# A change to a kernel

A Trainium2 kernel in raw Bass. Each change is traced through the code before it is run; then its result is given, and at the end why.

## The inputs

From the reference program:

~~~python
kernel_name = 'mk_flamingo_gated_d1_seqx_r8_8a1ce5'
~~~

The reference program's inputs, by name, type and shape:

~~~text
x: float32 [128, 64, 128]
ctx_1024: float32 [128, 64, 128]
g_xattn: float32 [1]
g_ffn: float32 [1]
L0_xattn_Wq: float32 [128, 128]
L0_xattn_Wk: float32 [128, 128]
L0_xattn_Wv: float32 [128, 128]
L0_xattn_Wp: float32 [128, 128]
L0_xattn_bp: float32 [128]
L0_ffn_gate_kernel: float32 [128, 8]
L0_ffn_w0_kernel: float32 [8, 128, 256]
L0_ffn_w1_kernel: float32 [8, 128, 256]
L0_ffn_wo_kernel: float32 [8, 256, 128]
~~~

## The kernel

This version passes the check below. Parts that the changes do not touch are left out, as marked.

~~~python
from contextlib import ExitStack
import concourse.bass as bass
from concourse import mybir
F32 = mybir.dt.float32
BF16 = mybir.dt.bfloat16
F32R = mybir.dt.float32r
U32 = mybir.dt.uint32
ALU = mybir.AluOpType
ACT = mybir.ActivationFunctionType
AX_X = mybir.AxisListType.X
P = 128
NB, S, D = 128, 64, 128
H, DH = 16, 8
NT = NB * S // P
PAIRS = H // 2
E, HID = 8, 256
ET = 2 * P
CAP = NT * P + ET
SPARE = E
ZROWS = E * CAP + SPARE * ET
ROW = D + 2
NET = 2 * NT * P // ET + E
NOWHERE = 2 * NT * P
EPS = 1e-5
SCALE = float(DH) ** -0.5
# ... lines 26 to 29 left out
class Tile:
    def __init__(self, unroll, turn, k):
        self.unroll, self.turn, self.k = unroll, turn, k
        self.val = k if turn is None else unroll * turn + k
    @property
    def lap(self):
        return self.k // self.unroll + (0 if self.turn is None else self.turn)
    def buf(self, n):
        return self.k % n
    def __add__(self, n):
        return Tile(self.unroll, self.turn, self.k + n)
class Pipeline:
    def __init__(self, tiles, behind, ahead, unroll, steady):
        self.tiles, self.unroll, self.steady = tiles, unroll, steady
        self.first, self.last = -ahead, tiles - 1 + behind
        self.turns = (tiles - ahead - steady) // unroll
    def at(self, step, off):
        turn, u = step
        if turn is None:
            return Tile(self.unroll, None, u + off) if 0 <= u + off < self.tiles else None
        return Tile(self.unroll, turn, self.steady + u + off)
    def run(self, eng, body):
        for t in range(self.first, self.steady):
            body((None, t))
        with eng.Fori(0, self.turns) as turn:
            for u in range(self.unroll):
# ... lines 56 to 62 stand in the diff
def wait_for(eng, sem, t, back=0, per=1, part=None):
    v = per * (t.val - back) + (per if part is None else part + 1)
    if isinstance(v, int) and v <= 0:
        return
    eng.wait_ge(sem, v)
def wait_slot(eng, sems, t, per, back=0):
    v = per * (t.lap + 1 - back // t.unroll)
    if isinstance(v, int) and v <= 0:
        return
    eng.wait_ge(sems[t.buf(t.unroll)], v)
def carry(eng):
    eng.nop(nofuse=True)
def flamingo_block(nc, A, out):
    with ExitStack() as ctx:
        def sb(name, shape, dt=F32):
            return ctx.enter_context(nc.sbuf_tensor(name, shape, dt))
        def ps(name, banks=1):
            return ctx.enter_context(nc.psum_tensor(name, [P, banks, 512] if banks > 1 else [P, 512], F32))
        def sem(name):
# ... lines 82 to 87 stand in the diff
        wT = sb("wT", [P, 4, D])
# ... lines 89 to 91 left out
        gcol = sb("gcol", [P, 2])
# ... lines 93 to 107 stand in the diff
        kvr = sb("kvr", [P, 2, 2 * D])
# ... lines 109 to 115 left out
        on = sb("on", [P, 2, D])
        oT = sb("oT", [P, 2, D])
        zp = sb("zp", [P, 4, 2, ROW])
# ... lines 119 to 137 stand in the diff
        psH = [ps("psH0", 2), ps("psH1", 2)]
        psX = ps("psX")
        psK = ps("psK")
        psO = ps("psO")
        psG = ps("psG")
        weights_in, experts_in, tiles_in = sem("weights_in"), sem("experts_in"), sem("tiles_in")
# ... lines 144 to 164 stand in the diff
        ntf = sb("ntf", [P, E])
# ... lines 166 to 184 left out
        count_ps, table_step, filled, e_const = sem("count_ps"), sem("table_step"), sem("filled"), sem("e_const")
# ... lines 186 to 189 left out
        lists, results = A["lists"], A["results"]
        x_d = A["x"].rearrange("b s d -> (b s) d").rearrange("(t p) d -> p t d", p=P)
        c_d = A["ctx_1024"].rearrange("b s d -> (b s) d").rearrange("(t p) d -> p t d", p=P)
        o_d = out.rearrange("b s d -> (b s) d").rearrange("(t p) d -> p t d", p=P)
        def one(ap, t):
            return ap[:, t.val, :] if isinstance(t.val, int) else ap[:, bass.ds(t.val, 1), :].squeeze(1)
# ... lines 196 to 207 left out
        with nc.Block() as block:
            @block.sync
            def _(sp):
                def load(t):
# ... lines 212 to 231 stand in the diff
                    sp.dma_start(wo[:, e, :, :], A["L0_ffn_wo_kernel"][e].rearrange("(k h) d -> h k d", k=2)).then_inc(experts_in, 16)
                sp.wait_ge(e_const, 5)
# ... lines 234 to 256 left out
                def combine_step(s):
                    if t := COMBINE.at(s, 0):
                        wait_for(sp, total_done, t, back=4)
                        carry(sp)
                        sp.dma_start(yy[:, t.buf(4), :, :, :].rearrange("p i j d -> p i (j d)"),
                                     r_d[:, bass.ds(t.val, 1), :, :].squeeze(1)).then_inc(y_in[t.buf(4)], 16)
                COMBINE.run(sp, combine_step)
            @block.tensor
# ... lines 265 to 270 stand in the diff
                pe.wait_ge(wT_sb, 2)
# ... lines 272 to 277 stand in the diff
                            if h == 0:
# ... lines 279 to 281 left out
                            for b in range(2):
                                for g in (2 * h, 2 * h + 1):
                                    r, c = slice(32 * g, 32 * g + 32), slice(b * S, (b + 1) * S)
                                    last = pe.matmul(psH[h][c, g % 2, 0:256], qT[r, t.buf(2), c], kmask[r, t.buf(2), :, c],
                                                     start=True, stop=False, skip_group_check=True)
                            last.then_inc(s_ps, 1)
                    def shift(h):
                        if t := ATTENTION.at(s, 1):
                            wait_for(pe, mx_done, t, per=2, part=h)
                            for g in (2 * h, 2 * h + 1):
                                last = pe.matmul(psH[h][:, g % 2, 0:256], minus[:, :],
# ... lines 293 to 295 left out
                    def turn(h):
                        if t := ATTENTION.at(s, 1):
                            wait_for(pe, exp_done, t, per=2, part=h)
                            for n in range(4):
                                o = 256 + n % 2 * P
                                last = pe.transpose(psH[h][:, n // 2, o:o + P], ex[:, t.buf(2), h, n * P:(n + 1) * P], ident[:, :])
                            last.then_inc(p_ps, 1)
# ... lines 303 to 309 stand in the diff
                            for b in range(2):
                                o = n % 4 * P + b * S
# ... lines 312 to 364 stand in the diff
                def experts_step(s):
                    if t := EXPERTS.at(s, 2):
                        wait_slot(pe, z_in, t, 16)
                        wait_for(pe, ez_sb, t, back=2)
                        for h in range(2):
                            last = pe.transpose(psZ[t.buf(2)][:, h * P:(h + 1) * P], zin[:, t.buf(8), h, 0:D], ident[:, :])
# ... lines 371 to 392 left out
            def _(act):
# ... lines 394 to 405 left out
                act.wait_ge(zero_ready, 3)
                def attention_step(s):
                    def exponentials(h):
# ... lines 409 to 426 stand in the diff
                        for b in range(2):
                            for c in range(2):
                                src = kvr[b * S:(b + 1) * S, t.buf(2), D:2 * D] \
# ... lines 430 to 436 stand in the diff
                        wait_for(act, xc_ps, t)
                        wait_for(act, kv_ps, t, back=2)
                        nc.scalar.copy(xcT[:, t.buf(2), :], psX[:, 0:2 * P]).then_inc(xc_sb, 1)
# ... lines 440 to 444 left out
                    if t := ATTENTION.at(s, -1):
                        wait_for(act, z_ps, t)
                        wait_for(act, lg_ps, t, back=2)
                        nc.scalar.copy(zTs[:, t.buf(2), :], psG[:, P:2 * P]).then_inc(z_sb, 1)
                    if t := ATTENTION.at(s, 3):
                        wait_for(act, q_ps, t)
# ... lines 451 to 459 stand in the diff
                    pad_list(act, e)
                def experts_step(s):
# ... lines 462 to 465 left out
                    if t := EXPERTS.at(s, 0):
                        wait_for(act, y_ps, t)
                        wait_slot(act, y_out, t, 32, back=8)
                        for h in range(2):
                            last = nc.scalar.activation(ys[:, t.buf(8), h, :], psY[t.buf(2)][:, h * D:(h + 1) * D], ACT.Copy,
                                                        scale=zin[:, t.buf(8), h, D + 1:D + 2])
                        last.then_inc(y_sb, 1)
                EXPERTS.run(act, experts_step)
                def combine_step(s):
                    if t := COMBINE.at(s, 0):
                        wait_for(act, total_done, t)
                        act.dma_start(o_c[:, bass.ds(t.val, 1), :, :].squeeze(1), xr_c[:, bass.ds(t.val, 1), :, :].squeeze(1)).then_inc(out_done, 16)
                COMBINE.run(act, combine_step)
                act.wait_ge(out_done, 16 * (NT // CHUNK))
# ... lines 480 to 497 stand in the diff
                            wait_for(dve, s_ps, t, per=2, part=h)
                            wait_for(dve, shift_ps, t, back=1, per=2, part=h)
# ... lines 500 to 507 stand in the diff
                        kv = psK[:, 0:2 * D].rearrange("p (a f) -> p a f", a=2)
                        cs = cosT[:, :].unsqueeze(1).broadcast_to([P, 2, D])
                        nc.vector.tensor_tensor(ropA[:, t.buf(2), :].rearrange("p (a f) -> p a f", a=2), kv, cs, ALU.mult)
                        swapped = psK[:, 0:2 * D].rearrange("p (a f o) -> p a f o", a=2, o=2)[:, :, :, ::-1]
                        sn = sinT[:, :].rearrange("p (f o) -> p f o", o=2).unsqueeze(1).broadcast_to([P, 2, D // 2, 2])
                        nc.vector.tensor_tensor(ropB[:, t.buf(2), :].rearrange("p (a f o) -> p a f o", a=2, o=2),
# ... lines 514 to 528 stand in the diff
                        o = psO[:, 0:PAIRS * VW].rearrange("p (h w) -> p h w", w=DH + 1)
                        nc.vector.reciprocal(rden[:, :], o[:, :, DH]).then_inc(rden_done, 1)
                        wait_for(dve, rden_done, t)
                        nc.vector.tensor_tensor(on[:, t.buf(2), :].rearrange("p (h w) -> p h w", w=DH), o[:, :, 0:DH],
                                                rden[:, :].unsqueeze(2).broadcast_to([P, H, DH]), ALU.mult).then_inc(on_done, 1)
                    if t := ATTENTION.at(s, 2):
                        wait_for(dve, kT_ps, t)
# ... lines 536 to 584 stand in the diff
                        nc.vector.max(top[:, t.buf(4), :], psG[:, 256:256 + E]).then_inc(top_done, 1)
# ... lines 586 to 608 stand in the diff
                dve.wait_ge(table_step, 1)
                nc.vector.tensor_tensor(padrow[:, :], cnt[:, :], base[:, :], ALU.add).then_inc(table_step, 1)
# ... lines 611 to 630 left out
                dve.wait_ge(table_step, 11)
# ... lines 632 to 637 stand in the diff
                        wait_for(dve, b_ps, t, back=2)
                        nc.vector.tensor_copy(wcur[:, t.buf(2), :, :], w01[:, bass.ds(e, 1), :, :].squeeze(1)).then_inc(w_done, 1)
# ... lines 640 to 658 left out
            def _(pool):
                nc.gpsimd.memset(ident[:, :], 0.0).then_inc(ident_ready, 1)
                pool.wait_ge(ident_ready, 1)
# ... lines 662 to 668 stand in the diff
                pool.wait_ge(bias_ready, 1)
                nc.gpsimd.iota(iot[:, :], pattern=[[1, E]], base=0, channel_multiplier=0,
                               allow_small_or_imprecise_dtypes=True).then_inc(route_ready, 1)
# ... lines 672 to 684 left out
                nc.gpsimd.iota(pad[:, :, D:D + 1].bitcast(U32), pattern=[[0, 2], [0, 1]], base=NOWHERE, channel_multiplier=0).then_inc(e_const, 1)
                def attention_step(s):
# ... lines 687 to 739 stand in the diff
                        wait_for(pool, y_sb, t)
                        carry(pool)
# ... lines 742 to 758 left out
def kernel(**inputs):
# ... lines 760 to 765 left out
    for name, a in [(n, inputs[n]) for n in _INS] + list(shape_constants().items()):
        a = _np.ascontiguousarray(a)
        arrays[f"in_{name}_dram"] = a
        args[name] = nc.dram_tensor(f"in_{name}_dram", a.shape, _mybir.dt.from_np(a.dtype), kind="ExternalInput").ap()
    args["lists"] = nc.dram_tensor("lists", (ZROWS, ROW), F32, kind="Internal").ap()
    args["results"] = nc.dram_tensor("results", (2 * NT * P, D), F32, kind="Internal").ap()
# ... lines 772 to 775 left out
~~~

## The check

Each version is built for the chip and then run in the instruction-level simulator with its race detector on. The run must end, and the outputs must be finite and agree with the reference within bounds. A version can fail by a data race, a semaphore race, a deadlock, NaN or inf, wrong values, a read of memory that it has not written, or a refusal by the build. The simulator fills memory that was never written with NaN and refuses most reads of bytes that still belong to an earlier tile.

## Change 1, to the kernel above

~~~diff
--- before.py
+++ after.py
@@ -56,7 +56,7 @@
                 body((turn, u))
         for t in range(self.steady + self.unroll * self.turns, self.last + 1):
             body((None, t))
-ATTENTION = Pipeline(NT, behind=4, ahead=4, unroll=4, steady=9)
+ATTENTION = Pipeline(NT, behind=5, ahead=3, unroll=4, steady=9)
 EXPERTS = Pipeline(NET, behind=1, ahead=2, unroll=8, steady=10)
 CHUNK = 4
 COMBINE = Pipeline(NT // CHUNK, behind=0, ahead=0, unroll=4, steady=4)
@@ -82,6 +82,9 @@
             return ctx.enter_context(nc.semaphore(name))
         xres = sb("xres", [P, NT, D])
         cring = sb("cring", [P, 4, D])
+        xring = sb("xring", [P, 4, D])
+        xb = sb("xb", [P, 4, D])
+        x1r = sb("x1r", [P, 4, D])
         ident = sb("ident", [P, P])
         minus = sb("minus", [P, P], F32R)
         wnat = sb("wnat", [P, 4, D])
@@ -93,15 +96,18 @@
         tg = sb("tg", [P, 2])
         bp = sb("bp", [P, D])
         bpg = sb("bpg", [P, D])
-        mhalf = sb("mhalf", [P, 2])
-        gatew = sb("gatew", [P, D])
+        mhalf = sb("mhalf", [P, 4])
+        gatew = sb("gatew", [P, E])
+        gatec = sb("gatec", [P, E])
+        mean_of = sb("mean_of", [P, P])
+        wst, wmv = sb("wst", [P, 6]), sb("wmv", [P, 2])
         w01 = sb("w01", [P, E, 2, HID])
         wo = sb("wo", [P, E, 2, D])
         st1, st2 = sb("st1", [P, 2, 6]), sb("st2", [P, 2, 6])
-        mv1, mv2 = sb("mv1", [P, 4, 2]), sb("mv2", [P, 2, 2])
-        ve1, ve2 = sb("ve1", [P, 4]), sb("ve2", [P, 2, 1])
-        rs1, rs2 = sb("rs1", [P, 4]), sb("rs2", [P, 2, 1])
-        xn = sb("xn", [P, 2, D])
+        mv = sb("mv", [P, 2, 4, 2])
+        ve = sb("ve", [P, 2, 4])
+        rs = sb("rs", [P, 2, 4])
+        nmr = sb("nmr", [P, 2, 2])
         xcT = sb("xcT", [P, 2, 2 * D])
         ropA = sb("ropA", [P, 2, 2 * D])
         ropB = sb("ropB", [P, 2, 2 * D])
@@ -119,19 +125,19 @@
         zTs = sb("zTs", [P, 2, D])
         top = sb("top", [P, 4, 8])
         idx = sb("idx", [P, 4, 8], U32)
-        idf = sb("idf", [P, 2, 2, 2])
-        gap = sb("gap", [P, 2, 2])
-        egap = sb("egap", [P, 2, 2])
-        den2 = sb("den2", [P, 2])
-        rden2 = sb("rden2", [P, 2])
+        idf = sb("idf", [P, 4, 2])
+        gap = sb("gap", [P, 4])
+        gaps = sb("gaps", [P, 4])
+        egap = sb("egap", [P, 4])
+        den2 = sb("den2", [P, 4])
         iot = sb("iot", [P, E])
         base = sb("base", [P, E])
-        oh = sb("oh", [P, 2, 2, 2, E])
-        chosen = sb("chosen", [P, 2, 2, E], BF16)
-        before = sb("before", [P, 2, 2, E], BF16)
-        place = sb("place", [P, 2, E])
-        hit = sb("hit", [P, 2, 2, E])
-        dest = sb("dest", [P, 2, 2, 2], U32)
+        oh = sb("oh", [P, 4, 2, E])
+        chosen = sb("chosen", [P, 4, E], BF16)
+        before = sb("before", [P, 4, E], BF16)
+        place = sb("place", [P, 4, E])
+        hit = sb("hit", [P, 4, 2, E])
+        dest = sb("dest", [P, 4, 2], U32)
         tokid = sb("tokid", [P, NT, 2], U32)
         lower = sb("lower", [P, P], BF16)
         allone = sb("allone", [P, P], BF16)
@@ -144,21 +150,22 @@
         ident_ready, zero_ready, ones_ready = sem("ident_ready"), sem("zero_ready"), sem("ones_ready")
         minus_ready = sem("minus_ready")
         wT_ps, wT_sb, tanh_ready, bias_ready = sem("wT_ps"), sem("wT_sb"), sem("tanh_ready"), sem("bias_ready")
-        st1_done, mv1_done, ve1_done, rs1_done = sem("st1_done"), sem("mv1_done"), sem("ve1_done"), sem("rs1_done")
-        xn_done, xb_done, xc_ps, xc_sb = sem("xn_done"), sem("xb_done"), sem("xc_ps"), sem("xc_sb")
+        st1_done, mv1_done, ve_done, rs_done, nm_done = sem("st1_done"), sem("mv1_done"), sem("ve_done"), sem("rs_done"), sem("nm_done")
+        xb_done, xc_ps, xc_sb = sem("xb_done"), sem("xc_ps"), sem("xc_sb")
         q_ps, kv_ps, q_sb, rope_done = sem("q_ps"), sem("kv_ps"), sem("q_sb"), sem("rope_done")
         v9_done, kT_ps, k_sb = sem("v9_done"), sem("kT_ps"), sem("k_sb")
         s_ps, mx_done, shift_ps, exp_done = sem("s_ps"), sem("mx_done"), sem("shift_ps"), sem("exp_done")
         p_ps, p_sb, pv_ps, rden_done, on_done = sem("p_ps"), sem("p_sb"), sem("pv_ps"), sem("rden_done"), sem("on_done")
         oT_ps, oT_sb, attn_ps, x1_done = sem("oT_ps"), sem("oT_sb"), sem("attn_ps"), sem("x1_done")
-        st2_done, mv2_done, ve2_done, rs2_done = sem("st2_done"), sem("mv2_done"), sem("ve2_done"), sem("rs2_done")
+        st2_done, mv2_done, wq_step, gate_ps, gate_ready, wo_ready = sem("st2_done"), sem("mv2_done"), sem("wq_step"), sem("gate_ps"), sem("gate_ready"), sem("wo_ready")
         zn_done, z_ps, z_sb, lg_ps, lg_sb = sem("zn_done"), sem("z_ps"), sem("z_sb"), sem("lg_ps"), sem("lg_sb")
-        kvr_done, z2_done, top_done, idf_done = sem("kvr_done"), sem("z2_done"), sem("top_done"), sem("idf_done")
-        oh_done, gap_done, egap_done, chosen_done = sem("oh_done"), sem("gap_done"), sem("egap_done"), sem("chosen_done")
-        before_done, place_ps, den2_done, rden2_done = sem("before_done"), sem("place_ps"), sem("den2_done"), sem("rden2_done")
+        kvr_done, top_done, idf_done = sem("kvr_done"), sem("top_done"), sem("idf_done")
+        oh_done, gap_done, gaps_done, egap_done, chosen_done = sem("oh_done"), sem("gap_done"), sem("gaps_done"), sem("egap_done"), sem("chosen_done")
+        before_done, place_ps, den2_done = sem("before_done"), sem("place_ps"), sem("den2_done")
         weight_done, place_done, hit_done, dest_done = sem("weight_done"), sem("place_done"), sem("hit_done"), sem("dest_done")
         tok_done, route_ready, pad_ready, spare_out = sem("tok_done"), sem("route_ready"), sem("pad_ready"), sem("spare_out")
         row_out = [sem(f"row_out{i}") for i in range(4)]
+        x1_out = [sem(f"x1_out{i}") for i in range(4)]
         pad = sb("pad", [P, 2, ROW])
         cnt = sb("cnt", [P, E])
         ntu = sb("ntu", [P, 2, E], U32)
@@ -212,20 +219,28 @@
                     wait_for(sp, tiles_in, t, back=1, per=32)
                     carry(sp)
                     wait_for(sp, xc_ps, t, back=4)
+                    wait_for(sp, xb_done, t, back=4)
+                    wait_for(sp, st1_done, t, back=4)
                     carry(sp)
-                    sp.dma_start(one(xres, t), one(x_d, t)).then_inc(tiles_in, 16)
+                    sp.dma_start(xring[:, t.buf(4), :], one(x_d, t)).then_inc(tiles_in, 16)
                     sp.dma_start(cring[:, t.buf(4), :], one(c_d, t)).then_inc(tiles_in, 16)
+                def keep(t):
+                    wait_for(sp, x1_done, t)
+                    carry(sp)
+                    sp.dma_start(one(xres, t), x1r[:, t.buf(4), :]).then_inc(x1_out[t.buf(4)], 16)
                 load(Tile(4, None, 0))
                 for n, w in enumerate(("L0_xattn_Wq", "L0_xattn_Wk", "L0_xattn_Wv", "L0_xattn_Wp")):
                     sp.dma_start(wnat[:, n, :], A[w]).then_inc(weights_in, 16)
                 load(Tile(4, None, 1))
-                sp.wait_ge(zero_ready, 3)
-                sp.dma_start(gatew[:, 0:E], A["L0_ffn_gate_kernel"]).then_inc(weights_in, 16)
-                for t in range(2, 4):
+                sp.dma_start(gatew[:, :], A["L0_ffn_gate_kernel"]).then_inc(weights_in, 16)
+                for t in range(2, 8):
                     load(Tile(4, None, t))
-                with sp.Fori(1, NT // 4) as turn:
+                with sp.Fori(2, NT // 4) as turn:
                     for u in range(4):
                         load(Tile(4, turn, u))
+                        keep(Tile(4, turn, u - 8))
+                for t in range(NT - 8, NT):
+                    keep(Tile(4, None, t))
                 sp.dma_start(w01[:, :, 0, :], A["L0_ffn_w0_kernel"].rearrange("e d h -> d e h")).then_inc(experts_in, 16)
                 sp.dma_start(w01[:, :, 1, :], A["L0_ffn_w1_kernel"].rearrange("e d h -> d e h")).then_inc(experts_in, 16)
                 for e in range(E):
@@ -265,6 +280,7 @@
             def _(pe):
                 pe.wait_ge(weights_in, 16 * 11)
                 pe.wait_ge(ident_ready, 2)
+                pe.wait_ge(wq_step, 3)
                 for n in range(4):
                     last = pe.transpose(psH[0][:, 0, n * D:(n + 1) * D], wnat[:, n, :], ident[:, :])
                 last.then_inc(wT_ps, 1)
@@ -272,6 +288,8 @@
                 pe.wait_ge(ones_ready, 1)
                 pe.wait_ge(minus_ready, 1)
                 pe.wait_ge(route_ready, 5)
+                pe.matmul(psG[:, 0:E], mean_of[:, :], gatew[:, :], start=True, stop=True).then_inc(gate_ps, 1)
+                pe.wait_ge(gate_ready, 1)
                 def attention_step(s):
                     def scores(h):
                         if t := ATTENTION.at(s, 1):
@@ -303,7 +321,7 @@
                     scores(0)
                     scores(1)
                     if t := ATTENTION.at(s, 0):
-                        wait_for(pe, v9_done, t, per=4)
+                        wait_for(pe, v9_done, t)
                         wait_for(pe, x1_done, t, back=1)
                         wait_for(pe, p_sb, t, per=2, part=1)
                         for n in range(PAIRS):
@@ -312,53 +330,51 @@
                                 last = pe.matmul(psO[b * S:(b + 1) * S, n * VW:n * VW + VPAD], pT[:, t.buf(2), n // 4, o:o + S],
                                                  v9[:, t.buf(4), b, n * VW:n * VW + VPAD], start=True, stop=True)
                         last.then_inc(pv_ps, 1)
-                    if (t := ATTENTION.at(s, -2)) and t.buf(2):
-                        q = t.buf(4) // 2
+                    if (t := ATTENTION.at(s, -2)) and t.buf(4) == 3:
                         wait_for(pe, chosen_done, t)
-                        wait_for(pe, before_done, t)
+                        wait_for(pe, before_done, t, back=1)
                         wait_for(pe, lg_sb, t)
-                        pe.matmul(psG[:, 384:384 + 2 * E], lower[:, :], chosen[:, q, :, :], start=True, stop=False)
-                        pe.matmul(psG[:, 384:384 + 2 * E], allone[:, :], before[:, q, :, :], start=False, stop=True).then_inc(place_ps, 2)
+                        pe.matmul(psG[:, 384:384 + 4 * E], lower[:, :], chosen[:, :, :], start=True, stop=False)
+                        pe.matmul(psG[:, 384:384 + 4 * E], allone[:, :], before[:, :, :], start=False, stop=True).then_inc(place_ps, 4)
                     shift(0)
                     if t := ATTENTION.at(s, 2):
                         wait_for(pe, kvr_done, t)
                         pe.transpose(psK[:, 256:384], kvr[:, t.buf(2), 0:D], ident[:, :]).then_inc(kT_ps, 1)
                     shift(1)
                     if t := ATTENTION.at(s, 3):
-                        wait_for(pe, xn_done, t)
                         wait_for(pe, tiles_in, t, per=32)
                         wait_for(pe, q_sb, t, back=1)
-                        pe.transpose(psX[:, 0:P], xn[:, t.buf(2), :], ident[:, :])
+                        pe.transpose(psX[:, 0:P], xring[:, t.buf(4), :], ident[:, :])
                         pe.transpose(psX[:, P:2 * P], cring[:, t.buf(4), :], ident[:, :]).then_inc(xc_ps, 1)
                     if t := ATTENTION.at(s, 0):
                         wait_for(pe, on_done, t)
                         pe.transpose(psO[:, 256:384], on[:, t.buf(2), :], ident[:, :]).then_inc(oT_ps, 1)
                     turn(0)
-                    if t := ATTENTION.at(s, 3):
-                        wait_for(pe, xc_sb, t)
-                        pe.matmul(psX[:, 2 * P:3 * P], wT[:, 0, :], xcT[:, t.buf(2), 0:P], start=True, stop=True).then_inc(q_ps, 1)
                     if t := ATTENTION.at(s, -1):
-                        wait_for(pe, zn_done, t)
+                        wait_for(pe, x1_done, t)
                         wait_for(pe, lg_sb, t, back=1)
-                        if (n := ATTENTION.at(s, -2)) and n.buf(2):
+                        if (n := ATTENTION.at(s, -2)) and n.buf(4) == 3:
                             wait_for(pe, place_done, n)
-                        pe.transpose(psG[:, P:2 * P], zp[:, t.buf(4), 0, 0:D], ident[:, :]).then_inc(z_ps, 1)
+                        pe.transpose(psG[:, P:2 * P], x1r[:, t.buf(4), :], ident[:, :]).then_inc(z_ps, 1)
                     if t := ATTENTION.at(s, 0):
                         wait_for(pe, oT_sb, t)
                         pe.matmul(psO[:, 384:512], oT[:, t.buf(2), :], wT[:, 3, :], start=True, stop=True).then_inc(attn_ps, 1)
                     turn(1)
+                    if t := ATTENTION.at(s, -1):
+                        wait_for(pe, z_sb, t)
+                        pe.matmul(psG[:, 256:256 + E], zTs[:, t.buf(2), :], gatec[:, :], start=True, stop=True).then_inc(lg_ps, 1)
                     if t := ATTENTION.at(s, 3):
+                        wait_for(pe, xc_sb, t)
+                        pe.matmul(psX[:, 2 * P:3 * P], wT[:, 0, :], xcT[:, t.buf(2), 0:P], start=True, stop=True).then_inc(q_ps, 1)
                         wait_for(pe, k_sb, t, back=1)
                         pe.matmul(psK[:, 0:2 * D], xcT[:, t.buf(2), P:2 * P], wT[:, 1:3, :], start=True, stop=True).then_inc(kv_ps, 1)
-                    if t := ATTENTION.at(s, -1):
-                        wait_for(pe, z_sb, t)
-                        pe.matmul(psG[:, 256:384], zTs[:, t.buf(2), :], gatew[:, :], start=True, stop=True).then_inc(lg_ps, 1)
                 ATTENTION.run(pe, attention_step)
                 pe.wait_ge(before_done, NT)
                 for n in (place_done, lg_sb, x1_done):
                     pe.wait_ge(n, NT)
-                pe.matmul(psG[:, 0:E], allone[:, :], before[:, 0, 0, :], start=True, stop=True).then_inc(count_ps, 1)
+                pe.matmul(psG[:, 0:E], allone[:, :], before[:, 0, :], start=True, stop=True).then_inc(count_ps, 1)
                 pe.wait_ge(experts_in, 16 * (2 + E))
+                pe.wait_ge(wo_ready, 1)
                 pe.wait_ge(table_step, 12)
                 for n, per in ((exp_done, 2), (p_sb, 2), (q_sb, 1), (k_sb, 1), (oT_sb, 1)):
                     pe.wait_ge(n, per * NT)
@@ -409,18 +425,26 @@
                         if t := ATTENTION.at(s, 1):
                             wait_for(act, shift_ps, t, per=2, part=h)
                             wait_for(act, p_ps, t, back=2, per=2)
+                            wait_for(act, rs_done, t + (0 if t.buf(2) else 1))
                             nc.scalar.activation(ex[:, t.buf(2), h, :].rearrange("p (g c) -> p g c", g=2), psH[h][:, :, 0:256],
-                                                 ACT.Exp, scale=SCALE).then_inc(exp_done, 1)
+                                                 ACT.Exp, scale=rs[:, t.buf(4) // 2, t.buf(2):t.buf(2) + 1]).then_inc(exp_done, 1)
                     def probabilities(h):
                         if t := ATTENTION.at(s, 1):
                             wait_for(act, p_ps, t, per=2, part=h)
                             wait_for(act, pv_ps, t, back=2)
                             nc.scalar.copy(pT[:, t.buf(2), h, :].rearrange("p (g c) -> p g c", g=2),
                                            psH[h][:, :, 256:512]).then_inc(p_sb, 1)
-                    if (t := ATTENTION.at(s, -2)) and t.buf(2):
-                        wait_for(act, gap_done, t)
+                    if (t := ATTENTION.at(s, -2)) and t.buf(4) == 3:
+                        wait_for(act, gaps_done, t)
                         wait_for(act, weight_done, t, back=4)
-                        nc.scalar.activation(egap[:, t.buf(4) // 2, :], gap[:, t.buf(4) // 2, :], ACT.Exp).then_inc(egap_done, 2)
+                        nc.scalar.activation(egap[:, :], gaps[:, :], ACT.Exp).then_inc(egap_done, 4)
+                    if t := ATTENTION.at(s, -4):
+                        o = t + (0 if t.buf(2) else 1)
+                        wait_for(act, nm_done, o)
+                        wait_slot(act, row_out, t, 32, back=4)
+                        nc.scalar.activation(zp[:, t.buf(4), :, 0:D], x1r[:, t.buf(4), :].unsqueeze(1).broadcast_to([P, 2, D]), ACT.Identity,
+                                             scale=rs[:, t.buf(4) // 2, 2 + t.buf(2):3 + t.buf(2)],
+                                             bias=nmr[:, t.buf(4) // 2, t.buf(2):t.buf(2) + 1]).then_inc(zn_done, 1)
                     if t := ATTENTION.at(s, 1):
                         wait_for(act, kvr_done, t)
                         wait_for(act, pv_ps, t, back=4)
@@ -430,7 +454,8 @@
                                     .rearrange("p (n c w) -> p n c w", c=2, w=DH)[:, :, c, :]
                                 dst = v9[c * S:(c + 1) * S, t.buf(4), b, 0:PAIRS * VW] \
                                     .rearrange("p (n c w) -> p n c w", c=2, w=DH + 1)[:, :, c, 0:DH]
-                                nc.scalar.copy(dst, src).then_inc(v9_done, 1)
+                                last = nc.scalar.copy(dst, src)
+                        last.then_inc(v9_done, 1)
                     exponentials(0)
                     exponentials(1)
                     if t := ATTENTION.at(s, 3):
@@ -451,9 +476,10 @@
                         wait_for(act, s_ps, t, back=2, per=2)
                         nc.scalar.copy(qT[:, t.buf(2), :], psX[:, 2 * P:3 * P]).then_inc(q_sb, 1)
                     probabilities(1)
-                    if t := ATTENTION.at(s, -1):
-                        nc.scalar.copy(zp[:, t.buf(4), 1, 0:D], zp[:, t.buf(4), 0, 0:D]).then_inc(z2_done, 1)
                 ATTENTION.run(act, attention_step)
+                act.wait_ge(experts_in, 16 * (2 + E))
+                every = wo[:, :, :, :].rearrange("p e k d -> p (e k d)")
+                nc.scalar.activation(every, every, ACT.Copy, scale=tg[:, 1:2]).then_inc(wo_ready, 1)
                 nc.scalar.activation(warm[:, :], tg[:, 0:1], ACT.Silu).then_inc(warm_done, 1)
                 act.wait_ge(table_step, 2)
                 for e in range(1, E, 2):
@@ -480,18 +506,25 @@
             @block.vector
             def _(dve):
                 nc.vector.memset(v9[:, :, :, :], 0.0).then_inc(zero_ready, 1)
-                nc.vector.memset(gatew[:, :], 0.0).then_inc(zero_ready, 1)
+                nc.vector.memset(mean_of[:, :], 1.0 / D).then_inc(zero_ready, 1)
                 nc.vector.memset(mhalf[:, :], -0.5).then_inc(zero_ready, 1)
                 dve.wait_ge(zero_ready, 3)
                 ones = v9[:, :, :, 0:PAIRS * VW].rearrange("p u b (n w) -> p (u b) n w", w=VW)
                 nc.vector.memset(ones[0:S, :, :, DH], 1.0)
                 nc.vector.memset(ones[S:P, :, :, VW - 1], 1.0).then_inc(ones_ready, 1)
                 dve.wait_ge(weights_in, 16 * 11)
+                nc.vector.bn_stats(wst[:, :], wnat[:, 0, :]).then_inc(wq_step, 1)
+                dve.wait_ge(wq_step, 1)
+                nc.vector.bn_aggr(wmv[:, :], wst[:, :]).then_inc(wq_step, 1)
+                dve.wait_ge(wq_step, 2)
+                nc.vector.tensor_scalar(wnat[:, 0, :], wnat[:, 0, :], wmv[:, 0:1], SCALE, ALU.subtract, ALU.mult).then_inc(wq_step, 1)
                 dve.wait_ge(tanh_ready, 1)
                 nc.vector.tensor_scalar(bpg[:, :], bp[:, :], tg[:, 0:1], None, ALU.mult).then_inc(bias_ready, 1)
                 dve.wait_ge(ident_ready, 2)
                 nc.vector.tensor_scalar(minus[:, :], ident[:, :], -1.0, None, ALU.mult).then_inc(minus_ready, 1)
                 dve.wait_ge(route_ready, 5)
+                dve.wait_ge(gate_ps, 1)
+                nc.vector.tensor_tensor(gatec[:, :], gatew[:, :], psG[:, 0:E], ALU.subtract).then_inc(gate_ready, 1)
                 def attention_step(s):
                     def maxima(h):
                         if t := ATTENTION.at(s, 1):
@@ -500,8 +533,7 @@
                             nc.vector.tensor_reduce(mx[:, 8 * h:8 * h + 8].rearrange("p (g n) -> p g n", g=2),
                                                     psH[h][:, :, 0:256].rearrange("p g (n k) -> p g n k", k=S),
                                                     AX_X, ALU.max).then_inc(mx_done, 1)
-                    pair = t if (t := ATTENTION.at(s, -2)) and t.buf(2) else None
-                    choice = t if (t := ATTENTION.at(s, -1)) and t.buf(2) else None
+                    batch = t if (t := ATTENTION.at(s, -2)) and t.buf(4) == 3 else None
                     if t := ATTENTION.at(s, 2):
                         wait_for(dve, kv_ps, t)
                         wait_for(dve, kvr_done, t, back=2)
@@ -514,15 +546,10 @@
                                                 swapped, sn, ALU.mult).then_inc(rope_done, 1)
                     maxima(0)
                     maxima(1)
-                    if t := ATTENTION.at(s, 3):
-                        wait_for(dve, rs1_done, t)
-                        wait_for(dve, xc_ps, t, back=2)
-                        nc.vector.tensor_scalar(xn[:, t.buf(2), :], one(xres, t), mv1[:, t.buf(4), 0:1],
-                                                rs1[:, t.buf(4):t.buf(4) + 1], ALU.subtract, ALU.mult).then_inc(xn_done, 1)
-                    if t := pair:
+                    if t := batch:
                         wait_for(dve, place_ps, t)
-                        nc.vector.tensor_tensor(place[:, :, :], psG[:, 384:384 + 2 * E].rearrange("p (u e) -> p u e", u=2),
-                                                base[:, :].unsqueeze(1).broadcast_to([P, 2, E]), ALU.add).then_inc(place_done, 2)
+                        nc.vector.tensor_tensor(place[:, :, :], psG[:, 384:384 + 4 * E].rearrange("p (u e) -> p u e", u=4),
+                                                base[:, :].unsqueeze(1).broadcast_to([P, 4, E]), ALU.add).then_inc(place_done, 4)
                     if t := ATTENTION.at(s, 0):
                         wait_for(dve, pv_ps, t)
                         wait_for(dve, oT_ps, t, back=2)
@@ -536,49 +563,49 @@
                         wait_for(dve, s_ps, t, back=2, per=2)
                         nc.vector.tensor_tensor(kmask[:, t.buf(2), :, :], psK[:, 256:384].unsqueeze(1).broadcast_to([P, 4, D]),
                                                 hmask[:, :].unsqueeze(2).broadcast_to([P, 4, D]), ALU.mult).then_inc(k_sb, 1)
-                    if t := ATTENTION.at(s, -1):
-                        wait_for(dve, rs2_done, t)
-                        wait_slot(dve, row_out, t, 32, back=4)
-                        nc.vector.tensor_scalar(zp[:, t.buf(4), 0, 0:D], one(xres, t), mv2[:, t.buf(2), 0:1],
-                                                rs2[:, t.buf(2), :], ALU.subtract, ALU.mult).then_inc(zn_done, 1)
-                    if t := pair:
-                        q, r = t.buf(4) // 2, slice(t.buf(4) - 1, t.buf(4) + 1)
+                    if t := batch:
                         wait_for(dve, egap_done, t)
-                        nc.vector.tensor_scalar(den2[:, :], egap[:, q, :], 1.0, None, ALU.add).then_inc(den2_done, 2)
+                        nc.vector.tensor_scalar(den2[:, :], egap[:, :], 1.0, None, ALU.add).then_inc(den2_done, 4)
                         wait_for(dve, place_done, t)
-                        nc.vector.tensor_tensor(hit[:, :, :, :], oh[:, q, :, :, :],
-                                                place[:, :, :].unsqueeze(2).broadcast_to([P, 2, 2, E]), ALU.mult).then_inc(hit_done, 2)
+                        nc.vector.tensor_tensor(hit[:, :, :, :], oh[:, :, :, :],
+                                                place[:, :, :].unsqueeze(2).broadcast_to([P, 4, 2, E]), ALU.mult).then_inc(hit_done, 4)
                         wait_for(dve, den2_done, t)
-                        nc.vector.reciprocal(rden2[:, :], den2[:, :]).then_inc(rden2_done, 2)
-                    if t := pair:
+                        for i in (3, 2, 1, 0):
+                            wait_slot(dve, row_out, t + -i, 32, back=4)
+                        nc.vector.reciprocal(zp[:, :, 0, D + 1], den2[:, :]).then_inc(weight_done, 2)
                         wait_for(dve, hit_done, t)
-                        for i in (1, 0):
-                            wait_slot(dve, row_out, t + -i, 32, back=4)
                         with nc.allow_low_precision(reason="a row's number: whole and below 2**24"):
-                            nc.vector.tensor_reduce(dest[:, q, :, :], hit[:, :, :, :], AX_X, ALU.add).then_inc(dest_done, 2)
-                        wait_for(dve, rden2_done, t)
-                        nc.vector.tensor_scalar(zp[:, r, 0, D + 1], rden2[:, :], tg[:, 1:2], None, ALU.mult).then_inc(weight_done, 1)
-                        nc.vector.scalar_tensor_tensor(out=zp[:, r, 1, D + 1], in0=rden2[:, :], scalar=tg[:, 1:2],
-                                                       in1=egap[:, q, :], op0=ALU.mult, op1=ALU.mult).then_inc(weight_done, 1)
-                    if (u := ATTENTION.at(s, 4)) and not u.buf(2):
+                            nc.vector.tensor_reduce(dest[:, :, :], hit[:, :, :, :], AX_X, ALU.add).then_inc(dest_done, 4)
+                        wait_for(dve, weight_done, t, back=2)
+                        nc.vector.tensor_tensor(zp[:, :, 1, D + 1], zp[:, :, 0, D + 1], egap[:, :], ALU.mult).then_inc(weight_done, 2)
+                    if (t := ATTENTION.at(s, -1)) and t.buf(2):
+                        b = t.buf(4) // 2
+                        wait_for(dve, rs_done, t, back=-4)
+                        wait_for(dve, zn_done, t, back=4)
+                        nc.vector.scalar_tensor_tensor(out=nmr[:, b, :], in0=mv[:, b, 2:4, 0], scalar=-1.0,
+                                                       in1=rs[:, b, 2:4], op0=ALU.mult, op1=ALU.mult).then_inc(nm_done, 2)
+                    if (u := ATTENTION.at(s, 3)) and not u.buf(2):
                         wait_for(dve, tiles_in, u + 1, per=32)
                         wait_for(dve, mv1_done, u, back=1)
                         for t in (u, u + 1):
                             carry(dve)
-                            nc.vector.bn_stats(st1[:, t.buf(2), :], one(xres, t)).then_inc(st1_done, 1)
+                            nc.vector.bn_stats(st1[:, t.buf(2), :], xring[:, t.buf(4), :]).then_inc(st1_done, 1)
                     if t := ATTENTION.at(s, 0):
                         wait_for(dve, attn_ps, t)
                         wait_for(dve, xb_done, t)
-                        nc.vector.tensor_tensor(one(xres, t), psO[:, 384:512], one(xres, t), ALU.add).then_inc(x1_done, 1)
-                    if (u := ATTENTION.at(s, 4)) and not u.buf(2):
+                        wait_for(dve, zn_done, t, back=4)
+                        wait_slot(dve, x1_out, t, 16, back=4)
+                        nc.vector.tensor_tensor(x1r[:, t.buf(4), :], psO[:, 384:512], xb[:, t.buf(4), :], ALU.add).then_inc(x1_done, 1)
+                    if (u := ATTENTION.at(s, 3)) and not u.buf(2):
                         for t in (u, u + 1):
                             wait_for(dve, st1_done, t)
+                            wait_for(dve, rs_done, t + (0 if t.buf(2) else 1), back=4)
                             carry(dve)
-                            nc.vector.bn_aggr(mv1[:, t.buf(4), :], st1[:, t.buf(2), :]).then_inc(mv1_done, 1)
+                            nc.vector.bn_aggr(mv[:, t.buf(4) // 2, t.buf(2), :], st1[:, t.buf(2), :]).then_inc(mv1_done, 1)
                     if t := ATTENTION.at(s, 0):
                         wait_for(dve, x1_done, t)
                         carry(dve)
-                        nc.vector.bn_stats(st2[:, t.buf(2), :], one(xres, t)).then_inc(st2_done, 1)
+                        nc.vector.bn_stats(st2[:, t.buf(2), :], x1r[:, t.buf(4), :]).then_inc(st2_done, 1)
                     if t := ATTENTION.at(s, -1):
                         wait_for(dve, lg_ps, t)
                         carry(dve)
@@ -586,23 +613,22 @@
                     if t := ATTENTION.at(s, 0):
                         wait_for(dve, st2_done, t)
                         carry(dve)
-                        nc.vector.bn_aggr(mv2[:, t.buf(2), :], st2[:, t.buf(2), :]).then_inc(mv2_done, 1)
+                        nc.vector.bn_aggr(mv[:, t.buf(4) // 2, 2 + t.buf(2), :], st2[:, t.buf(2), :]).then_inc(mv2_done, 1)
                     if t := ATTENTION.at(s, -1):
                         wait_for(dve, top_done, t)
                         carry(dve)
                         nc.vector.max_index(idx[:, t.buf(4), :], top[:, t.buf(4), :], psG[:, 256:256 + E]).then_inc(lg_sb, 1)
-                    if t := choice:
-                        q, r = t.buf(4) // 2, slice(t.buf(4) - 1, t.buf(4) + 1)
-                        wait_for(dve, egap_done, t, back=4)
-                        nc.vector.tensor_tensor(gap[:, q, :], top[:, r, 1], top[:, r, 0], ALU.subtract).then_inc(gap_done, 2)
+                    if (t := ATTENTION.at(s, -1)) and t.buf(4) == 3:
+                        wait_for(dve, gaps_done, t, back=4)
+                        nc.vector.tensor_tensor(gap[:, :], top[:, :, 1], top[:, :, 0], ALU.subtract).then_inc(gap_done, 4)
                         wait_for(dve, lg_sb, t)
-                        nc.vector.tensor_copy(idf[:, q, :, :], idx[:, r, 0:2]).then_inc(idf_done, 2)
+                        nc.vector.tensor_copy(idf[:, :, :], idx[:, :, 0:2]).then_inc(idf_done, 4)
                         wait_for(dve, idf_done, t)
-                        nc.vector.tensor_tensor(oh[:, q, :, :, :], iot[:, :].unsqueeze(1).unsqueeze(1).broadcast_to([P, 2, 2, E]),
-                                                idf[:, q, :, :].unsqueeze(3).broadcast_to([P, 2, 2, E]), ALU.is_equal).then_inc(oh_done, 2)
+                        nc.vector.tensor_tensor(oh[:, :, :, :], iot[:, :].unsqueeze(1).unsqueeze(1).broadcast_to([P, 4, 2, E]),
+                                                idf[:, :, :].unsqueeze(3).broadcast_to([P, 4, 2, E]), ALU.is_equal).then_inc(oh_done, 4)
                         wait_for(dve, oh_done, t)
-                        wait_for(dve, place_ps, t, back=4)
-                        nc.vector.tensor_tensor(chosen[:, q, :, :], oh[:, q, :, 0, :], oh[:, q, :, 1, :], ALU.add).then_inc(chosen_done, 2)
+                        wait_for(dve, before_done, t, back=4)
+                        nc.vector.tensor_tensor(chosen[:, :, :], oh[:, :, 0, :], oh[:, :, 1, :], ALU.add).then_inc(chosen_done, 4)
                 ATTENTION.run(dve, attention_step)
                 dve.wait_ge(count_ps, 1)
                 nc.vector.tensor_copy(cnt[:, :], psG[:, 0:E]).then_inc(table_step, 1)
@@ -632,6 +658,8 @@
                 nc.vector.tensor_tensor(table[:, 1, :], tfl[:, 1, :], first_row[:, :], ALU.add).then_inc(table_step, 1)
                 dve.wait_ge(table_step, 12)
                 dve.wait_ge(experts_in, 16 * (2 + E))
+                for n in x1_out:
+                    dve.wait_ge(n, 16 * (NT // 4))
                 def experts_step(s):
                     if t := EXPERTS.at(s, 2):
                         e = expert(dve, t)
@@ -662,7 +690,7 @@
                 nc.gpsimd.affine_select(out=ident[:, :], in_=ident[:, :], compare_op=ALU.not_equal, fill=1.0, base=0,
                                         pattern=[[-1, P]], channel_multiplier=1).then_inc(ident_ready, 1)
                 nc.gpsimd.memset(allone[:, :], 1.0).then_inc(route_ready, 1)
-                nc.gpsimd.memset(before[:, :, :, :], 0.0).then_inc(route_ready, 1)
+                nc.gpsimd.memset(before[:, :, :], 0.0).then_inc(route_ready, 1)
                 pool.wait_ge(route_ready, 2)
                 pool.wait_ge(zero_ready, 3)
                 pool.wait_ge(ones_ready, 1)
@@ -687,53 +715,56 @@
                     if t := ATTENTION.at(s, 2):
                         wait_for(pool, rope_done, t)
                         wait_for(pool, kT_ps, t, back=2)
-                        wait_for(pool, v9_done, t, back=2, per=4)
+                        wait_for(pool, v9_done, t, back=2)
                         nc.gpsimd.tensor_tensor(kvr[:, t.buf(2), :], ropA[:, t.buf(2), :], ropB[:, t.buf(2), :],
                                                 ALU.add).then_inc(kvr_done, 1)
-                    if t := ATTENTION.at(s, -4):
-                        pair = t + (0 if t.buf(2) else 1)
-                        wait_for(pool, dest_done, pair)
-                        wait_for(pool, weight_done, pair)
-                        wait_for(pool, tok_done, pair)
-                        wait_for(pool, z2_done, t)
+                    if (t := ATTENTION.at(s, -2)) and t.buf(4) == 3:
+                        src = tokid[:, t.val - 3:t.val + 1, :] if isinstance(t.val, int) else tokid[:, bass.ds(t.val - 3, 4), :]
+                        for i in (3, 2, 1, 0):
+                            wait_slot(pool, row_out, t + -i, 32, back=4)
+                        carry(pool)
+                        nc.gpsimd.tensor_copy(zp[:, :, :, D].bitcast(U32), src).then_inc(tok_done, 4)
+                        wait_for(pool, place_ps, t)
+                        wait_for(pool, before_done, t, back=1)
+                        nc.gpsimd.tensor_tensor(before[:, 0, :], before[:, 3, :], chosen[:, 3, :], ALU.add).then_inc(before_done, 1)
+                    if t := ATTENTION.at(s, 3):
+                        wait_for(pool, tiles_in, t, per=32)
+                        wait_for(pool, x1_done, t, back=4)
+                        nc.gpsimd.tensor_tensor(xb[:, t.buf(4), :], xring[:, t.buf(4), :], bpg[:, :], ALU.add).then_inc(xb_done, 1)
+                    if t := ATTENTION.at(s, -5):
+                        end = t + (3 - t.buf(4))
+                        wait_for(pool, dest_done, end)
+                        wait_for(pool, weight_done, end)
+                        wait_for(pool, tok_done, end)
+                        wait_for(pool, zn_done, t)
                         carry(pool)
                         for j in range(2):
                             nc.gpsimd.indirect_dma_start(
-                                lists, bass.IndirectOffsetOnAxis(ap=dest[:, t.buf(4) // 2, t.buf(2), j:j + 1], axis=0),
+                                lists, bass.IndirectOffsetOnAxis(ap=dest[:, t.buf(4), j:j + 1], axis=0),
                                 zp[:, t.buf(4), j, :], None).then_inc(row_out[t.buf(4)], 16)
-                    if t := ATTENTION.at(s, 3):
-                        wait_for(pool, xn_done, t)
-                        nc.gpsimd.tensor_tensor(one(xres, t), one(xres, t), bpg[:, :], ALU.add).then_inc(xb_done, 1)
-                    if (t := ATTENTION.at(s, -2)) and t.buf(2):
-                        r = slice(t.buf(4) - 1, t.buf(4) + 1)
-                        src = tokid[:, t.val - 1:t.val + 1, :] if isinstance(t.val, int) else tokid[:, bass.ds(t.val - 1, 2), :]
-                        for i in (1, 0):
-                            wait_slot(pool, row_out, t + -i, 32, back=4)
-                        carry(pool)
-                        nc.gpsimd.tensor_copy(zp[:, r, :, D].bitcast(U32), src).then_inc(tok_done, 2)
-                    if (t := ATTENTION.at(s, 4)) and not t.buf(2):
-                        r = slice(t.buf(4), t.buf(4) + 2)
-                        wait_for(pool, mv1_done, t + 1)
-                        wait_for(pool, xn_done, t, back=3)
-                        carry(pool)
-                        nc.gpsimd.tensor_scalar(ve1[:, r], mv1[:, r, 1], EPS, None, ALU.add).then_inc(ve1_done, 2)
-                        wait_for(pool, ve1_done, t + 1)
-                        nc.gpsimd.tensor_tensor(rs1[:, r], ve1[:, r], mhalf[:, :], ALU.pow).then_inc(rs1_done, 2)
-                    if t := ATTENTION.at(s, 0):
-                        wait_for(pool, mv2_done, t)
-                        carry(pool)
-                        nc.gpsimd.tensor_scalar(ve2[:, t.buf(2), :], mv2[:, t.buf(2), 1:2], EPS, None, ALU.add).then_inc(ve2_done, 1)
-                        wait_for(pool, ve2_done, t)
-                        wait_for(pool, zn_done, t, back=2)
-                        nc.gpsimd.tensor_tensor(rs2[:, t.buf(2), :], ve2[:, t.buf(2), :], mhalf[:, 0:1], ALU.pow).then_inc(rs2_done, 1)
-                    if (t := ATTENTION.at(s, -1)) and t.buf(2):
-                        q = t.buf(4) // 2
+                    t, u = ATTENTION.at(s, 0), ATTENTION.at(s, 3)
+                    if (t and t.buf(2)) or (u and not u.buf(2)):
+                        b = t.buf(4) // 2 if t else u.buf(4) // 2
+                        r = slice(0 if u else 2, 4 if t else 2)
+                        if u:
+                            wait_for(pool, mv1_done, u + 1)
+                            wait_for(pool, exp_done, u + 1, back=4, per=2)
+                        if t:
+                            wait_for(pool, mv2_done, t)
+                            wait_for(pool, zn_done, t, back=4)
+                        nc.gpsimd.tensor_scalar(ve[:, b, r], mv[:, b, r, 1], EPS, None, ALU.add).then_inc(ve_done, 2)
+                        wait_for(pool, ve_done, u + 1 if u else t, back=0 if u else -4)
+                        nc.gpsimd.tensor_tensor(rs[:, b, r], ve[:, b, r], mhalf[:, r], ALU.pow).then_inc(rs_done, 2)
+                    if (t := ATTENTION.at(s, -1)) and t.buf(4) == 3:
+                        wait_for(pool, gap_done, t)
+                        wait_for(pool, egap_done, t, back=4)
+                        wait_for(pool, rs_done, t, back=-4)
+                        nc.gpsimd.tensor_tensor(gaps[:, :].rearrange("p (b i) -> p b i", b=2), gap[:, :].rearrange("p (b i) -> p b i", b=2),
+                                                rs[:, :, 2:4], ALU.mult).then_inc(gaps_done, 4)
                         wait_for(pool, chosen_done, t)
-                        wait_for(pool, before_done, t, back=2)
-                        nc.gpsimd.tensor_tensor(before[:, q, 1, :], before[:, q, 0, :], chosen[:, q, 0, :], ALU.add).then_inc(before_done, 1)
-                        wait_for(pool, before_done, t, back=1)
-                        wait_for(pool, place_ps, t, back=2)
-                        nc.gpsimd.tensor_tensor(before[:, 1 - q, 0, :], before[:, q, 1, :], chosen[:, q, 1, :], ALU.add).then_inc(before_done, 1)
+                        for i in range(3):
+                            wait_for(pool, before_done, t, back=4 - i)
+                            nc.gpsimd.tensor_tensor(before[:, i + 1, :], before[:, i, :], chosen[:, i, :], ALU.add).then_inc(before_done, 1)
                 ATTENTION.run(pool, attention_step)
                 def experts_step(s):
                     if t := EXPERTS.at(s, -1):
~~~

### Trace

1. The hunks in order.
 - `ATTENTION` becomes `behind=5, ahead=3`.
 - New rings `xring`, `xb`, `x1r`; new `gatec`, `mean_of`, `wst`, `wmv`; `mv`, `ve`, `rs` merge both norms; `nmr` is new and `xn` goes.
 - Routing buffers hold four tiles instead of pairs.
 - Semaphores: `ve_done`, `rs_done`, `nm_done`, `wq_step`, `gate_ps`, `gate_ready`, `wo_ready`, `gaps_done`, `x1_out[4]`.
 - SP: `load` fills `xring`; `keep` copies `x1r` to `xres`.
 - PE: gate mean matmul into psG, place matmul 32 columns wide, raw x and x1 transposed, q matmul moved later.
 - ACT: Exp scaled by `rs`, z written into `zp`, `v9_done` once per tile, `wo` scaled in place.
 - DVE: Wq centred, `gatec`, batch of four, `nmr`, x1 into `x1r`.
 - Pool: tokens and prefixes by four, `xb`, merged rsqrt, `gaps`, rows at offset -5.

2. Pipeline bounds. NT = 64, turns = (64-3-9)//4 = 13. The loop covers steps 9..60; the largest value is 48+9+3+3 = 63 and the smallest k is 9-5 = 4. The tail runs 61..68, and step 68 at offset -5 is tile 63. Every tile is met once.

3. SP order. `load(t)` waits `xc_ps`, `xb_done`, `st1_done` at t-3, so all three readers of the `xring` slot are done. In the loop `keep(Tile(4, turn, u - 8))` has value 4·turn+u-8 and buf (u-8)%4 = u; the tail keeps 56..63. Could SP and DVE block each other? DVE's x1 of tile t waits `x1_out` of t-4. That keep follows `load(t+4)`, which needs tile t's transpose, bias add and stats, all at step t-3. DVE's stats at odd step s need load(s+4), preceded by keep(s-5), which needs x1 of step s-5. No cycle. `load(4)` needs `xc_ps` ≥ 1, hence all 11 weight loads; `gatew` is issued before `load(2)`, so they do not depend on it.

4. The x1 ring. Writer: DVE at step t. Readers of tile t: PE transpose at t+1, stats, the keep DMA, and ACT's z at t+4. The overwrite at t+4 waits `zn_done` back=4 and `x1_out`; DVE has also waited `lg_ps` of tile t, issued after that transpose on PE, whose matmuls the Trainium skill's TensorE page says complete in program order. `xb` is overwritten only after `x1_done` back=4. The final read of `xres` is behind DVE's wait for 16·16 on each `x1_out`.

5. Merged rsqrt counts. Events fall on odd steps, each adding 2. Step -3: u=0, r=0:2, count 2, wait u+1 gives 2. Step 1: t=1, u=4, both give b=0, r=0:4, count 6, wait 6. Step 61: u absent, count 66, wait 61+4+1 = 66. Step 63: 68 and 68. Exp of tile 0 waits o=1, value 2, reached at step -3. `nmr` of pair (0,1) waits `rs_done` 6, reached at step 1.

6. Is `rs` overwritten too early? Columns 0:2 wait `exp_done` for tile u+1-4 with per=2, the last Exp using that half. Columns 2:4 wait `zn_done` for t-4, which itself waited `nm_done`, so DVE's `nmr` read is over. Pool's own `gaps` read at step t3+1 precedes the rewrite at t3+2, with Pool's waits for `before_done` and `ve_done` of later Pool instructions between them. `mv` columns 0:2 wait `rs_done` at o-3, exactly the earlier event for that half. `mv` columns 2:4 have no direct wait; DVE's earlier `wait_for(dve, zn_done, t, back=4)` leads through `nm_done` to `rs_done`, which closes it.

7. Could the z chain deadlock? At step s DVE's x1 needs z of tile s-4, early in ACT's step s. That needs `nm_done` from DVE step at most s-2 and `row_out` of tile s-8, issued at Pool step s-3. ACT's `egap` before it needs `gaps_done` from Pool step s-1, which needs `gap_done` of DVE step s-1. All go backward.

8. Batch counts, t=3. Step 4: `chosen_done` 4; Pool prefix waits 0, 1, 2 and reaches `before_done` 3. Step 5: PE waits 3, places, `place_ps` 4; Pool waits both and writes `before[:, 0, :]`, count 4. Batch t=7: `chosen` waits `before_done` 4, which implies PE's read of `chosen`, because Pool had waited `place_ps`. End: 64, as PE waits before `count_ps`. `weight_done`: reciprocal gives 2, wait back=2 is 2, then 4. `egap`, `gaps`, `gap` each wait on their reader with back=4.

9. `zp` and `dest`. DVE and Pool write all four slots at step t3+2 after `row_out` of the previous batch; its last row, tile t3-4, is issued at Pool step t3+1. Lap for k=7..4 is 1, so the wait is 32 per slot at turn 0. The row DMA waits `dest_done`, `weight_done`, `tok_done` at the batch end and `zn_done` of its tile. For t≡0 the batch end is computed in DVE step t+5, and none of DVE's waits before it needs Pool's row DMA of that step; Pool's `kvr` and token copy stand earlier.

10. psG bank. The Trainium skill's PSUM page warns that two engines on one bank and quadrant collide. The place matmul waits `lg_sb` of t; the z transpose waits `place_done` on batch steps and `lg_sb` back=1; logits wait `z_sb`, so ACT's read is over. The gate mean read ends before `gate_ready`. The two place matmuls are adjacent with start then stop, so no other start clears their bits between.

11. Arithmetic. `wnat` is transposed to give [in, out], so its free axis is the input; subtracting the row mean equals centring x. `mean_of` = 1/128 gives the column mean of the gate. Row scale `rs` is positive, so max and top-two order survive, and the gap is multiplied by `rs`. z = rs·x1 - mean·rs. tanh moves from the row weight to `wo`, a linear place. `gatew` no longer needs the removed memset since only E columns are read.

12. Operands. The `hit` and `oh` patterns keep three free dims. ACT takes scale and bias as [P, 1] pointers, which the Trainium skill's ScalarE page allows. Pool touches only SBUF in `gaps`, `xb` and `rs`. The single `v9_done` sits on the last of four FIFO copies. PE waits `wo_ready`; whether another engine reads `wo` stands in left-out lines. Some Pool and DVE instructions now follow register-valued waits without `carry`; neighbours such as the `kvr` add do so too, but the new scalar_tensor_tensor is not proved by that.

13. Weighing. No count, slot or order fails in the printed lines. The riskiest access is the rewrite of the shared `rs` and `mv` halves, closed for `rs` by `wait_for(pool, zn_done, t, back=4)` and the `exp_done` wait with back=4, and for `mv` by DVE's `rs_done` and `zn_done` waits. What remains is hidden readers of `wo` or `xres`. The forecast is a pass.

Verdict before the run: it passes the check (chance of passing: 80 in 100).

### Result

The version passed the check. It also gave the right result on a Trainium2 chip.

## Why change 1 passed

A near version failed with a data race:

~~~text
RaceCondition: Single-core race (core 0)
WRITE(xring) without proper synchronization with prior op READ(xring) which is DVE instruction #12, but this WRITE is only synchronized with DVE instructions through #11. The current op is SDMA packets on HWDGE queue of SP (qSPDynamicHW) engines 0,1,2,3,4,5,6,7,8,9,10,11,12,13,14,15 (#13 on engine 0).
Prior Instruction I-3853 : DVE BNStats wait:S[tiles_in]>=64 out=[dt.float32@st1_set:[[12, 128], [1, 6]]] in=[dt.float32@xring_set:[[512, 128], [1, 128]]]  update:S[st1_done]++1
[cut]
~~~

From that version to this one:

~~~diff
--- before.py
+++ after.py
@@ -221,4 +221,5 @@
                     wait_for(sp, xc_ps, t, back=4)
                     wait_for(sp, xb_done, t, back=4)
+                    wait_for(sp, st1_done, t, back=4)
                     carry(sp)
                     sp.dma_start(xring[:, t.buf(4), :], one(x_d, t)).then_inc(tiles_in, 16)
@@ -588,4 +589,5 @@
                         wait_for(dve, mv1_done, u, back=1)
                         for t in (u, u + 1):
+                            carry(dve)
                             nc.vector.bn_stats(st1[:, t.buf(2), :], xring[:, t.buf(4), :]).then_inc(st1_done, 1)
                     if t := ATTENTION.at(s, 0):
@@ -599,16 +601,21 @@
                             wait_for(dve, st1_done, t)
                             wait_for(dve, rs_done, t + (0 if t.buf(2) else 1), back=4)
+                            carry(dve)
                             nc.vector.bn_aggr(mv[:, t.buf(4) // 2, t.buf(2), :], st1[:, t.buf(2), :]).then_inc(mv1_done, 1)
                     if t := ATTENTION.at(s, 0):
                         wait_for(dve, x1_done, t)
+                        carry(dve)
                         nc.vector.bn_stats(st2[:, t.buf(2), :], x1r[:, t.buf(4), :]).then_inc(st2_done, 1)
                     if t := ATTENTION.at(s, -1):
                         wait_for(dve, lg_ps, t)
+                        carry(dve)
                         nc.vector.max(top[:, t.buf(4), :], psG[:, 256:256 + E]).then_inc(top_done, 1)
                     if t := ATTENTION.at(s, 0):
                         wait_for(dve, st2_done, t)
+                        carry(dve)
                         nc.vector.bn_aggr(mv[:, t.buf(4) // 2, 2 + t.buf(2), :], st2[:, t.buf(2), :]).then_inc(mv2_done, 1)
                     if t := ATTENTION.at(s, -1):
                         wait_for(dve, top_done, t)
+                        carry(dve)
                         nc.vector.max_index(idx[:, t.buf(4), :], top[:, t.buf(4), :], psG[:, 256:256 + E]).then_inc(lg_sb, 1)
                     if (t := ATTENTION.at(s, -1)) and t.buf(4) == 3:
~~~

The easiest place to break is the new four-slot `xring`. In the passing kernel x went into `one(xres, t)`, a separate place per tile, so no later load reused the bytes. Now `load(t)` overwrites the slot of tile t-4, which has three readers: the PE transpose, Pool's `xb` add and DVE's `bn_stats`.

`xc_ps` and `xb_done` cover the first two. For an even tile, only `wait_for(sp, st1_done, t, back=4)` covers the third. For tile 4 it waits for 1 - 4 + 4 = 1, the increment carried by tile 0's statistics.

The near version lacked that line. Its message names an SP DMA writing `xring` against I-3853, a `BNStats` that reads `xring` and waits for `tiles_in` >= 64. That value is 32·(1+1), the wait of the pair 0 and 1. The write was ordered with DVE only through #11, while the read was #12. The write is likely `load(4)` into slot 0; the message does not give its tile.

The rule comes from the message: a DMA write must be ordered after each earlier read of the same bytes, and here the waits on PE and Pool order DVE only through #11. The added wait supplies that edge in every trip. What each added `carry(dve)` contributes is not run separately. The version also gave the right result on the chip.

The trace in hindsight. The forecast was right. Step 3 decided it: it lists `xc_ps`, `xb_done` and `st1_done` at t-3 and says all three readers of the slot are done, which is exactly the edge the near version missed. One detail of step 3 is loose: for odd t the statistics of tile t are issued with their pair at step t-4, not t-3, which is earlier and leaves its no-cycle conclusion standing. Recounted: 13 turns, values to 63, `rs_done` at 2, 6, 66 and 68, `before_done` at 3 and 4, the row wait of 32.

The closing step ranked the `rs` and `mv` halves as riskiest; the near failure was in `xring`, though already closed. Step 12 left open hidden readers of `wo` and the waits without `carry`, and step 13 hidden readers of `wo` or `xres`; the pass shows no failure from these in this version.

To carry over. When per-tile storage becomes a ring refilled by DMA, list every engine that reads a slot and check that the refill waits on each one's own completion count for the tile being overwritten, or on a later count that covers it.
